# A change to a kernel

A Trainium2 kernel in raw Bass. Each change is traced through the code before it is run; then its result is given, and at the end why.

## The inputs

From the reference program:

~~~python
kernel_name = 'mk_macaron_d1_jaxref_r4_58db85'
~~~

The reference program's inputs, by name, type and shape:

~~~text
L0_attn_hidden_states: float32 [2, 1024, 512]
L0_attn_W_in: float32 [8512, 512]
L0_attn_conv_w: float32 [4352, 1, 4]
L0_attn_conv_b: float32 [4352]
L0_attn_dt_bias: float32 [64]
L0_attn_A_log: float32 [64]
L0_attn_D_param: float32 [64]
L0_attn_norm_w: float32 [4096]
L0_attn_W_out: float32 [512, 4096]
L0_ffn_router_w: float32 [8, 512]
L0_ffn_wg: float32 [8, 512, 256]
L0_ffn_wu: float32 [8, 512, 256]
L0_ffn_wd: float32 [8, 256, 512]
L0_ffn_sg_w: float32 [512, 256]
L0_ffn_sg_b: float32 [256]
L0_ffn_su_w: float32 [512, 256]
L0_ffn_su_b: float32 [256]
L0_ffn_sd_w: float32 [256, 512]
L0_ffn_sd_b: float32 [512]
~~~

## The kernel

This version passes the check below. Parts that the changes do not touch are left out, as marked.

~~~python
from contextlib import ExitStack
import concourse.bass as bass
from concourse import mybir
F32 = mybir.dt.float32
F32R = mybir.dt.float32r
BF16 = mybir.dt.bfloat16
ALU = mybir.AluOpType
ACT = mybir.ActivationFunctionType
AX = mybir.AxisListType
P = 128
D = 512
KT = D // P
BLK = 512
TPB = BLK // P
# ... lines 15 to 27 left out
class LayerNorm:
# ... lines 29 to 61 left out
        T = self.tiles
# ... lines 63 to 83 left out
    def transposes(self, eng, call, tiles):
        T = self.tiles
        for t in tiles:
# ... lines 87 to 89 left out
            for k in range(KT):
                last = eng.transpose(self.psum(t)[:, k, :], self.xn[:, t % 2, k * P:(k + 1) * P],
                                     self.ident)
            last.then_inc(self.s_tr, 1)
# ... lines 94 to 104 left out
def ffn_phase(nc, phase, x, hidden, w, out):
    E, _, I = w["wg"].shape
    IT = I // P
    T = x.shape[1]
# ... lines 109 to 112 left out
    with ctx:
# ... lines 114 to 144 left out
        s_const, s_small, s_route = sem("const"), sem("small"), sem("route")
# ... lines 146 to 156 left out
        def _(sp):
            if hidden is not None:
                rows = hidden.rearrange("a (t p) d -> p a t d", p=P)
                per = rows.shape[2]
                for b in range(NB):
                    a, t = b * TPB // per, b * TPB % per
                    sp.dma_start(x[:, b * TPB:(b + 1) * TPB, :],
                                 rows[:, a, t:t + TPB, :]).then_inc(s_x[b], 16)
            def load(turn, gate, up, down, first=False):
                if not first:
                    sp.wait_ge(s_split, turn * SPLITS - 2)
                sp.dma_start(raw_in[:, 0, :, :], gate.rearrange("(k p) i -> p k i", p=P)).then_inc(s_raw_in, 16)
                sp.dma_start(raw_in[:, 1, :, :], up.rearrange("(k p) i -> p k i", p=P)).then_inc(s_raw_in, 16)
                if not first:
                    sp.wait_ge(s_split, turn * SPLITS)
                sp.dma_start(raw_out[:, :, :], down.rearrange("(k p) d -> p k d", p=P)).then_inc(s_raw_out, 16)
            with nc.allow_non_contiguous_dma(reason="short vectors, once"):
                sp.dma_start(router[:, :, :], w["router_t"].rearrange("(k p) e -> p k e", p=P)).then_inc(s_small, 16)
                sp.dma_start(down_bias[:, :], w["sd_b"].partition_broadcast(P)).then_inc(s_small, 16)
                sp.dma_start(gate_bias[:, :], w["sg_b"].rearrange("(i p) -> p i", p=P)).then_inc(s_small, 16)
                sp.dma_start(up_bias[:, :], w["su_b"].rearrange("(i p) -> p i", p=P)).then_inc(s_small, 16)
            load(0, w["sg_w"], w["su_w"], w["sd_w"], first=True)
            with sp.Fori(0, E) as e:
                load(e + 1, w["wg"][e], w["wu"][e], w["wd"][e])
            if out is not None:
                rows = out.rearrange("a (t p) d -> p a t d", p=P)
                per = rows.shape[2]
                for b in range(NB):
                    a, t = b * TPB // per, b * TPB % per
                    sp.wait_ge(s_acc, (E * NB + b + 1) * TPB)
                    sp.dma_start(rows[:, a, t:t + TPB, :],
                                 x[:, b * TPB:(b + 1) * TPB, :]).then_inc(s_out, 16)
                sp.wait_ge(s_out, 16 * NB)
        @block.gpsimd
        def _(pool):
            build_identity(pool, ident[:, :], s_const, 0)
            pool.memset(one[:, :], 1.0).then_inc(s_const, 1)
            pool.memset(weight[:, E * T:(E + 1) * T], 0.5).then_inc(s_const, 1)
            pool.memset(earlier[:, :, :], 0.0).then_inc(s_const, 1)
            pool.wait_ge(s_const, 5)
            pool.affine_select(out=earlier[:, :, :], in_=earlier[:, :, :], compare_op=ALU.is_ge, fill=1.0,
                               base=0, pattern=[[-1, E], [1, E]], channel_multiplier=0).then_inc(s_const, 1)
            pool.wait_ge(s_small, 64)
# ... lines 200 to 232 left out
        def _(act):
# ... lines 234 to 256 left out
            act.wait_ge(s_small, 64)
# ... lines 258 to 281 left out
        def _(dve):
# ... lines 283 to 309 left out
            dve.wait_ge(s_small, 64)
# ... lines 311 to 316 left out
            dve.wait_ge(s_const, 6)
# ... lines 318 to 353 left out
        def _(pe):
            pe.wait_ge(s_const, 2)
            def inner(unit, turn, parity, b, first=False, tiles=range(IT)):
                c = slice(b * BLK, (b + 1) * BLK)
                for i in tiles:
                    if not first:
                        pe.wait_ge(s_h, unit * IT - IT + i + 1)
                    for j, (bank, done) in enumerate([(p_gate, s_gate), (p_up, s_up)]):
                        if b == 0:
                            pe.wait_ge(s_split, turn * SPLITS + 2 * j + 2)
                        for k in range(KT):
# ... lines 365 to 368 left out
                            last = pe.matmul(bank[:, i, :], wl, xt_hi[:, k, c], start=False,
                                             stop=(k == KT - 1))
                        last.then_inc(done, 1)
            def outer(unit, turn, parity, b, first=False):
# ... lines 373 to 378 left out
                for t in range(TPB):
# ... lines 380 to 382 left out
                    for k in range(IT):
# ... lines 384 to 386 left out
                        last = pe.matmul(p_down[:, t, :], hl, out_hi[:, parity, k, :], start=False,
                                         stop=(k == IT - 1))
                    last.then_inc(s_down, 1)
            def logits_columns(b):
# ... lines 391 to 394 left out
                for k in range(KT):
                    for j, (a, r) in enumerate([(xt_lo, router_lo), (xt_lo, router_hi),
                                                (xt_hi, router_lo), (xt_hi, router_hi)]):
                        last = pe.matmul(p_logits_t, r[:, k, :], a[:, k, c], start=(k == 0 and j == 0),
                                         stop=(k == KT - 1 and j == 3))
                last.then_inc(s_lgt, 1)
            def logits_rows(b):
# ... lines 402 to 404 left out
                for t in range(TPB):
                    last = pe.transpose(p_logits[:, t * E:(t + 1) * E], logits_t[:, t * P:(t + 1) * P],
                                        ident[0:E, 0:E])
                last.then_inc(s_lg, 1)
# ... lines 409 to 434 left out
def mamba_phase(nc, phase, x, batches, w):
    DI, _ = w["out_t"].shape
    HEADS = w["dt_bias"].shape[0]
    HD = DI // HEADS
    N = P
    T = x.shape[1] // batches
    NB = T // TPB
    CT = 2
    GC = CT * P
    GH = GC // HD
    G = DI // GC
    CPB = TPB
    UNITS = G * NB
    TAPS = w["conv_w"].shape[2]
    HALO = TAPS - 1
    CONV_TILES = w["conv_w"].shape[0] // P
# ... lines 451 to 455 left out
    with ctx:
# ... lines 457 to 466 left out
        taps = sb("taps", [P, CONV_TILES, TAPS])
        conv_bias = sb("conv_bias", [P, CONV_TILES])
        skip = sb("skip", [P, DI // P])
        norm_w = sb("norm_w", [P, DI // P])
        dt_bias, decay_rate = sb("dt_bias", [P, HEADS]), sb("decay_rate", [P, HEADS])
# ... lines 472 to 485 left out
        total = sb("total", [P, T, D])
# ... lines 487 to 489 left out
        state, decayed = sb("state", [P, GH, HD]), sb("decayed", [P, GH, HD])
# ... lines 491 to 493 left out
        xdt = sb("xdt", [P, CPB, GH, HD])
        xend = sb("xend", [P, CPB, GH, HD])
        mix = sb("mix", [P, 2, GH, P])
        y = sb("y", [P, CPB, GC])
# ... lines 498 to 509 left out
        p_y, p_st = ps("p_y", [P, 2, GH, HD]), ps("p_st", [P, BLK])
# ... lines 511 to 513 left out
        p_y_flat = p_y[:, :, :, :].rearrange("p a h d -> p (a h d)")
        s_const, s_small, s_rate = sem("const"), sem("small"), sem("rate")
        s_raw_x, s_raw_z, s_raw_out = sem("raw_x"), sem("raw_z"), sem("raw_out")
        s_split_x, s_split_z, s_scaled, s_split_out = (sem("split_x"), sem("split_z"), sem("scaled"),
                                                       sem("split_out"))
        s_dtt, s_dtt_copy = sem("dtt"), sem("dtt_copy")
        s_dt, s_arg, s_u, s_soft, s_cum, s_cumc = (sem("dt"), sem("arg"), sem("u"), sem("soft"), sem("cum"),
                                                   sem("cumc"))
        s_parts, s_last, s_clamp, s_exps, s_partt, s_partc = (sem("parts"), sem("last"), sem("clamp"),
                                                              sem("exps"), sem("partt"), sem("partc"))
        s_brow, s_browc, s_score, s_scorec, s_clear = (sem("brow"), sem("browc"), sem("score"),
                                                       sem("scorec"), sem("clear"))
        s_px, s_pz, s_xtr, s_dec, s_y2, s_st, s_ytr, s_pout = (
            sem("px"), sem("pz"), sem("xtr"), sem("dec"), sem("y2"), sem("st"), sem("ytr"), sem("pout"))
        s_xraw, s_xs, s_zs, s_exp, s_ghi, s_sq = (sem("xraw"), sem("xs"), sem("zs"), sem("exp"),
                                                  sem("ghi"), sem("sq"))
        s_conv, s_skip, s_g, s_glo, s_xdt, s_mix = (sem("conv"), sem("skip"), sem("g"), sem("glo"),
                                                    sem("xdt"), sem("mix"))
        s_car, s_y, s_state, s_acc, s_stage = (sem("car"), sem("y"), sem("state"), sem("acc"),
                                               sem("stage"))
        s_xend, s_decayed, s_sqs, s_min = sem("xend"), sem("decayed"), sem("sqs"), sem("min")
        s_stored, s_cumg = sem("stored"), sem("cumg")
        cum_parts = nc.dram_tensor(f"{phase}_cum_parts", [batches, PARTS, HEADS, T * P], BF16).ap()
        s_var, s_vara, s_root, s_fin, s_add = (sem("var"), sem("vara"), sem("root"), sem("fin"),
                                               sem("add"))
# ... lines 539 to 544 stand in the diff
        FIN_STEPS = 5
        def unit(k, gi, b):
            u = gi * NB + b
            return u + k * UNITS, u + NB + k * CONVS
# ... lines 549 to 564 stand in the diff
                    sp.wait_ge(s_split_x, stream * 4)
                    sp.wait_ge(s_split_z, z_steps)
                sp.dma_start(raw_x[:, :, :], in_t[:, :, bass.ds(x0, GC)]).then_inc(s_raw_x, 16)
                sp.dma_start(raw_z[:, :, 0:n], in_t[:, :, bass.ds(z0, n)]).then_inc(s_raw_z, 16)
            def load_out(n, gi):
                if not isinstance(n, int) or n > 0:
                    sp.wait_ge(s_split_out, n * 4)
                sp.dma_start(raw_out[:, :, :],
                             w["out_t"][bass.ds(gi * GC, GC), :].rearrange("(k p) d -> p k d", p=P)).then_inc(s_raw_out, 16)
            def load_cum(k, gi):
                for a in range(PARTS):
                    sp.dma_start(cum_g[a * GH:(a + 1) * GH, :],
                                 cum_parts[k, a, bass.ds(gi * GH, GH)]).then_inc(s_cumg, 16)
# ... lines 578 to 583 stand in the diff
                    sp.wait_ge(s_partc, k * 2 + a // 2 + 1)
                    part = (cum_hm, cum_l)[a // 2]
                    sp.dma_start(cum_parts[k, a],
                                 part[a % 2 * HEADS:(a % 2 + 1) * HEADS, :]).then_inc(s_stored, 16)
                sp.wait_ge(s_stored, (k + 1) * PARTS * 16)
                load_cum(k, 0)
                with sp.Fori(1, G) as gi:
                    load_in(gi + (sx + 1), gi * GC + X0, gi * 4 + (sz + 2), gi * GC + Z0)
                    sp.wait_ge(s_min, gi * (NB * CPB) + k * UNITS * CPB)
                    load_cum(k, gi)
                    load_out(gi + k * G, gi)
        @block.gpsimd
        def _(pool):
            build_identity(pool, ident[:, :], s_const, 0)
            build_identity(pool, ident16[:, :], s_const, 2)
            pool.memset(causal[:, :], 1.0).then_inc(s_const, 1)
            pool.memset(head_of[:, :], 0.0).then_inc(s_const, 1)
            pool.wait_ge(s_const, 6)
            pool.affine_select(out=causal[:, :], in_=causal[:, :], compare_op=ALU.is_ge, fill=0.0, base=0,
                               pattern=[[1, P]], channel_multiplier=-1).then_inc(s_const, 1)
            for a in range(PARTS):
                pool.affine_select(out=head_of[:, :], in_=head_of[:, :], compare_op=ALU.not_equal, fill=1.0,
                                   base=-a * GH, pattern=[[-1, GH]],
                                   channel_multiplier=1).then_inc(s_const, 1)
                pool.wait_ge(s_const, 8 + a)
            pool.memset(ones[:, :], 1.0).then_inc(s_const, 1)
            pool.memset(one[:, :], 1.0).then_inc(s_const, 1)
            pool.memset(xraw[:, 0, :, 0:HALO], 0.0).then_inc(s_const, 1)
            pool.wait_ge(s_const, 13)
# ... lines 613 to 625 left out
            def split_out(n, ct):
                pool.wait_ge(s_scaled, n * CT + ct + 1)
                split(out_hi[:, ct, :], out_lo[:, ct, :], raw_out[:, ct, :], s_split_out, n * 4 + 2 * ct)
# ... lines 629 to 634 left out
            def decay_x(k, gi, b, j, first=False):
                U, V = unit(k, gi, b)
                pool.wait_ge(s_xdt, U * 2 + j + 1)
                if not first:
                    pool.wait_ge(s_st, U * CPB - CPB + 2 * j + 2)
                c = b * CPB + 2 * j
                pool.tensor_tensor(xend[:, 2 * j:2 * j + 2, :, :], xdt[:, 2 * j:2 * j + 2, :, :],
                                   to_end_g[:, c:c + 2, :].unsqueeze(3).broadcast_to([P, 2, GH, HD]),
                                   ALU.mult).then_inc(s_xend, 1)
            def decay_scores(U, b, c):
                pool.wait_ge(s_exp, U * CPB + c + 1)
                pool.tensor_tensor(mix[:, c % 2, :, :], mix[:, c % 2, :, :],
                                   scores[:, b * CPB + c, :].unsqueeze(1).broadcast_to([P, GH, P]),
                                   ALU.mult).then_inc(s_mix, 1)
            def slot(k, gi, b, first=False, second=False, last=False, group0=False, last_group=False):
                U, V = unit(k, gi, b)
                gn, bn = (gi, 1) if b == 0 else (gi + 1, 0)
                def decay_state(c):
                    if b > 0 or c > 0:
                        pool.wait_ge(s_state, U * CPB + c)
                    pool.tensor_tensor(decayed[:, :, :], state[:, :, :],
                                       exp_last_g[:, b * CPB + c, :].unsqueeze(2).broadcast_to([P, GH, HD]),
                                       ALU.mult).then_inc(s_decayed, 1)
                def next_x(ct):
                    if b == 0 and not last_group:
                        pool.wait_ge(s_px, V * CT + CT + ct + 1)
                        split_x(gi + (k * (G + 1) + 2), ct)
                def next_z(ct):
                    if b == ct and not last_group:
# ... lines 664 to 685 stand in the diff
                next_x(0)
                next_x(1)
                if not last:
                    decay_x(k, gn, bn, 0)
                next_z(0)
                if not last:
                    decay_scores(U + 1, bn, 0)
            def last_squares(k):
                for ct in range(CT):
                    add_squares((k + 1) * UNITS - 1, NB - 1, ct)
            for k in range(batches):
                split_x_base = k * (G + 1)
                if k > 0:
                    pool.wait_ge(s_px, k * CONVS * CT)
                    pool.wait_ge(s_pz, k * UNITS * CT)
                pool.wait_ge(s_raw_z, split_x_base * 16 + 16)
                split(in_hi[:, CT, :, 0:HEADS], in_lo[:, CT, :, 0:HEADS], raw_z[:, :, 0:HEADS],
                      s_split_z, k * (4 * G + 2))
                if k > 0:
                    last_squares(k - 1)
                for ct in range(CT):
                    split_x(split_x_base, ct)
                if k > 0:
                    pool.wait_ge(s_var, k)
                pool.memset(square_sum[:, :], 0.0).then_inc(s_clear, 1)
                for ct in range(CT):
                    pool.wait_ge(s_px, (k * CONVS + NB - 1) * CT + ct + 1)
                    split_x(split_x_base + 1, ct)
                pool.wait_ge(s_dt, k + 1)
                for ct in range(CT):
# ... lines 716 to 730 stand in the diff
                    slot(k, gi, 1)
                slot(k, G - 1, 0, last_group=True)
                slot(k, G - 1, 1, last=True, last_group=True)
# ... lines 734 to 741 stand in the diff
                    act.wait_ge(s_conv, V * (CT * TAPS) - 2 * CT * TAPS + (ct + 1) * TAPS)
                if b > 0:
                    act.activation(xraw[:, b, ct, 0:HALO], xraw[:, b - 1, ct, BLK:BLK + HALO], ACT.Copy)
                act.activation(xraw[:, b, ct, HALO:], p_proj[:, ct, :], ACT.Copy).then_inc(s_xraw, 1)
            def silu_x(V, parity, ct):
                act.wait_ge(s_conv, V * (CT * TAPS) + (ct + 1) * TAPS)
                act.activation(xs[:, parity, ct, :], xs[:, parity, ct, :], ACT.Silu).then_inc(s_xs, 1)
            def silu_z(U, parity, ct, young=False):
                act.wait_ge(s_pz, U * CT + ct + 1)
                if not young:
                    act.wait_ge(s_sqs, U * CT - 2 * CT + ct + 1)
                act.activation(zs[:, parity, ct, :], p_proj[:, ct, :], ACT.Silu).then_inc(s_zs, 1)
            def rms_root(k):
                act.wait_ge(s_vara, k + 1)
                act.activation(root[:, :], var[:, :], ACT.Sqrt).then_inc(s_root, 1)
            def high(U, ct, second=False):
                act.wait_ge(s_g, U * CT + ct + 1)
                if not second:
                    act.wait_ge(s_pout, U * TPB)
                act.activation(g_hi[:, ct, :], g[:, ct, :], ACT.Copy).then_inc(s_ghi, 1)
            def square(U, b, ct):
                act.activation(zs[:, b, ct, :], g[:, ct, :], ACT.Square).then_inc(s_sq, 1)
            def exponents(U, b, c):
                act.wait_ge(s_min, U * CPB + c + 1)
                for h in range(GH):
                    ins = act.activation(mix[:, c % 2, h, :], mix[:, c % 2, h, :], ACT.Exp,
                                         bias=neg_cum_g[:, b * CPB + c, h:h + 1])
                ins.then_inc(s_exp, 1)
            def slot(k, gi, b, first=False, second=False, last=False):
# ... lines 771 to 774 left out
                if not last:
# ... lines 776 to 780 left out
                if not last:
                    raw(V + 1, 1 - b, 1)
                exponents(U, b, 3)
                if not last:
                    for ct in range(CT):
                        silu_x(V + 1, 1 - b, ct)
                    for ct in range(CT):
                        silu_z(U + 1, 1 - b, ct, first)
                    exponents(U + 1, 1 - b, 0)
                    exponents(U + 1, 1 - b, 1)
            for k in range(batches):
                V0 = k * CONVS
                def dt_copy(b):
                    act.wait_ge(s_dtt, k * NB + b + 1)
                    act.activation(dt_t[:, b * BLK:(b + 1) * BLK], p_dt_t[b], ACT.Copy).then_inc(s_dtt_copy, 1)
                if k == 0:
                    for b in range(NB):
                        lns.root(act, k, b)
                lns.high(act, k, range(TPB))
                dt_copy(0)
                lns.high(act, k, range(TPB, TPB + 2))
                raw(V0, 0, 0, first=k == 0)
                lns.high(act, k, range(TPB + 2, T))
                dt_copy(1)
# ... lines 805 to 810 stand in the diff
                    raw(V0 + 1, 1, ct, first=k == 0)
                U0, V_first = unit(k, 0, 0)
                for ct in range(CT):
                    raw(V_first, 0, ct)
                for ct in range(CT):
                    silu_z(U0, 0, ct, True)
                for b in range(NB):
                    for ct in range(CT):
                        act.wait_ge(s_conv, (V0 + b) * (CT * TAPS) + (ct + 1) * TAPS)
                        c = slice(b * BLK, (b + 1) * BLK)
                        act.activation(bc[:, ct, c], bc[:, ct, c], ACT.Silu).then_inc(s_xs, 1)
                act.wait_ge(s_cumc, k + 1)
                act.activation(exp_cum[:, :, :], cum[:, :, :], ACT.Exp).then_inc(s_exps, 1)
                act.wait_ge(s_last, k + 1)
                act.activation(exp_last[:, :, :], p_st[:, :].rearrange("p (t h) -> p t h", t=T),
                               ACT.Exp).then_inc(s_exps, 1)
                act.wait_ge(s_clamp, (k + 1) * 2)
                act.activation(to_end[:, :, :], to_end[:, :, :], ACT.Exp).then_inc(s_exps, 1)
                act.wait_ge(s_partt, k * 2 + 1)
                act.activation(cum_hm[:, :], p_tr[:, :].bitcast(BF16), ACT.Copy).then_inc(s_partc, 1)
                act.wait_ge(s_partt, k * 2 + 2)
                act.activation(cum_l[:, :], p_dec[:, :, :].rearrange("p h c -> p (h c)").bitcast(BF16),
                               ACT.Copy).then_inc(s_partc, 1)
                for j in range(2):
# ... lines 835 to 843 left out
                with act.Fori(1, G - 1) as gi:
                    slot(k, gi, 0)
                    slot(k, gi, 1)
                slot(k, G - 1, 0)
                slot(k, G - 1, 1, last=True)
# ... lines 849 to 857 left out
        def _(dve):
            def conv_step(V, b, ct, tile, dst, i):
                n = V * (CT * TAPS) + ct * TAPS
                src = xraw[:, b, ct, :]
                tap = taps[:, bass.ds(tile, 1), :]
                if i == 0:
                    dve.wait_ge(s_xraw, V * CT + ct + 1)
                    dve.tensor_scalar(dst, src[:, HALO:HALO + BLK], tap[:, 0, HALO:HALO + 1],
                                      conv_bias[:, bass.ds(tile, 1)], ALU.mult, ALU.add).then_inc(s_conv, 1)
# ... lines 867 to 877 left out
            def gate(k, gi, b, first=False):
                U, V = unit(k, gi, b)
                for ct in range(CT):
# ... lines 881 to 884 left out
                    dve.scalar_tensor_tensor(g[:, ct, :], xs[:, b, ct, :], skip[:, bass.ds(gi * CT + ct, 1)],
# ... lines 886 to 896 left out
            def accumulate(U, b, t):
                dve.wait_ge(s_pout, U * TPB + t + 1)
                tile = b * TPB + t
                dve.tensor_tensor(total[:, tile, :], p_out[:, t % 2, :], total[:, tile, :],
                                  ALU.add).then_inc(s_acc, 1)
            def stage(k, gi, first=False):
                heads = bass.ds(gi * GH, GH)
                U, _ = unit(k, gi, 0)
                if not first:
                    dve.wait_ge(s_exp, U * CPB)
                    dve.wait_ge(s_decayed, U * CPB)
                    dve.wait_ge(s_xend, U * 2)
                    dve.wait_ge(s_state, U * CPB)
# ... lines 910 to 913 left out
            def times_dt(k, gi, b, j, first=False):
# ... lines 915 to 917 left out
                if not first:
                    dve.wait_ge(s_y2, U * CPB - CPB + 2 * j + 2)
                    dve.wait_ge(s_xend, U * 2 - 2 + j + 1)
                c = b * CPB + 2 * j
                dve.tensor_tensor(xdt[:, 2 * j:2 * j + 2, :, :],
                                  p_tr[:, :].rearrange("p (c h d) -> p c h d", c=2, h=GH),
                                  dt[:, c:c + 2, heads].unsqueeze(3).broadcast_to([P, 2, GH, HD]),
                                  ALU.mult).then_inc(s_xdt, 1)
            def clamp(k, gi, b, c, first=False):
                U, _ = unit(k, gi, b)
                dve.wait_ge(s_dec, U * CPB + c + 1)
                if not (first and c < 2):
                    dve.wait_ge(s_y2, U * CPB + c - 1)
                cum_s = cum[:, b * CPB + c, bass.ds(gi * GH, GH)]
                dve.tensor_tensor(mix[:, c % 2, :, :], p_dec[:, :, :],
                                  cum_s.unsqueeze(2).broadcast_to([P, GH, P]), ALU.min).then_inc(s_min, 1)
            def slot(k, gi, b, first=False, second=False, last=False, group0=False):
# ... lines 935 to 937 left out
                gp, bp = (gi, 0) if b == 1 else (gi - 1, 1)
                def combine(c):
                    n = U * CPB + c
                    yc = y[:, c, :].rearrange("p (h d) -> p h d", h=GH)
                    dve.wait_ge(s_y2, n + 1)
                    dve.tensor_tensor(yc, p_y[:, 1, :, :],
                                      exp_cum[:, b * CPB + c, heads].unsqueeze(2).broadcast_to([P, GH, HD]),
# ... lines 945 to 948 left out
                                      decayed[:, :, :], ALU.add).then_inc(s_state, 1)
                    dve.wait_ge(s_car, n + 1)
                    dve.tensor_tensor(yc, p_y[:, 0, :, :], yc, ALU.add).then_inc(s_y, 1)
                def conv(ct, steps):
                    if not last:
                        conv_x(k, gn, bn, ct, steps, first)
                def add_out(t):
                    if not first:
                        accumulate(U - 1, bp, t)
                def next_stats(n):
                    if last and k + 1 < batches:
                        layer_norm_of(k + 1)
                        lns.stats(dve, k + 1, n)
                if not first:
                    gate(k, gp, bp, first=second)
                combine(0)
                clamp(k, gi, b, 2)
                if not first:
                    gate_low(U - 1)
                conv(0, (0, 1))
                next_stats(0)
                combine(1)
                conv(0, (2,))
                clamp(k, gi, b, 3)
# ... lines 973 to 979 stand in the diff
                combine(3)
                if not last:
                    if b == 1:
# ... lines 983 to 989 stand in the diff
                else:
                    add_out(3)
                    times_dt(k, gn, bn, 1)
                    clamp(k, gn, bn, 1)
            def scale_out(k, gi):
                for ct in range(CT):
                    dve.wait_ge(s_raw_out, (gi + k * G) * 16 + 16)
                    dve.tensor_scalar(raw_out[:, ct, :], raw_out[:, ct, :],
                                      norm_w[:, bass.ds(gi * CT + ct, 1)], None, ALU.mult).then_inc(s_scaled, 1)
            def layer_norm_of(k):
                lns.x_tile = lambda t: x[:, k * T + t, :]
            def mean_square(k):
                dve.wait_ge(s_var, k + 1)
                dve.tensor_scalar(var[:, :], p_var.rearrange("p (t a) -> p t a", a=2)[:, :, 0],
                                  1.0 / DI, RMS_EPS, ALU.mult, ALU.add).then_inc(s_vara, 1)
            def finish(k):
                dve.wait_ge(s_root, k + 1)
                refine_rsqrt(dve, link(dve, s_fin, k * FIN_STEPS), rstd[:, :], root[:, :], var[:, :], tmp[:, :])
# ... lines 1008 to 1015 stand in the diff
            for k in range(batches):
                lns.normalise(dve, k, 0)
                if k > 0:
                    for t in range(TPB):
                        accumulate(k * UNITS - 1, NB - 1, t)
# ... lines 1021 to 1026 stand in the diff
                v = dt[:, :, :]
                u, a, m = (x_.rearrange("p (t h) -> p t h", t=T) for x_ in work)
                step = link(dve, s_arg, k * 4)
                dve.wait_ge(s_dt, k + 1)
                step(dve.tensor_tensor(v, p_y_flat.rearrange("p (t h) -> p t h", t=T),
                                       dt_bias[:, :].unsqueeze(1).broadcast_to([P, T, HEADS]), ALU.add))
                step(dve.tensor_scalar(a, v, -1.0, None, ALU.mult))
                step(dve.tensor_tensor(a, a, v, ALU.min))
                step(dve.tensor_scalar(m, v, 0.0, None, ALU.max))
                for ct in range(CT):
                    for i in range(TAPS):
                        conv_bc(0, ct, i)
                dve.wait_ge(s_u, k + 1)
                step = link(dve, s_soft, k * SOFT_STEPS)
                q, r = a, v
                step(dve.tensor_scalar(r, u, 2.0, None, ALU.add))
                step(dve.reciprocal(r, r))
                step(dve.tensor_tensor(u, u, r, ALU.mult))
                step(dve.tensor_tensor(q, u, u, ALU.mult))
                step(dve.tensor_scalar(r, q, 1.0 / 21, None, ALU.mult))
                for n, c in enumerate((19, 17, 15, 13, 11, 9, 7, 5, 3)):
                    if n > 0:
                        dve.wait_ge(s_soft, k * SOFT_STEPS + 5 + n)
                    dve.scalar_tensor_tensor(r, r, 1.0 / c, q, ALU.add, ALU.mult).then_inc(s_soft, 1)
                    if n < CT * TAPS:
# ... lines 1052 to 1056 left out
                dve.wait_ge(s_rate, 1)
                step(dve.scalar_tensor_tensor(u, v, -1.0, decay_rate[:, :].unsqueeze(1).broadcast_to([P, T, HEADS]),
                                              ALU.mult, ALU.mult))
                conv_x(k, 0, 0, 0, (0, 1), True)
                dve.wait_ge(s_cum, k + 1)
                dve.tensor_copy(cum[:, :, :], p_y_flat.rearrange("p (t h) -> p t h", t=T)).then_inc(s_cumc, 1)
                conv_x(k, 0, 0, 0, (2,), True)
                dve.wait_ge(s_cumc, k + 1)
                step(dve.memset(part_l[:, :, 1, :], 0.0))
                step(dve.tensor_copy(part_hm[:, :, 0, :], cum[:, :, :]))
                step(dve.tensor_tensor(a, cum[:, :, :], part_hm[:, :, 0, :], ALU.subtract))
                dve.tensor_copy(part_hm[:, :, 1, :], a).then_inc(s_parts, 1)
                conv_x(k, 0, 0, 0, (3,), True)
                dve.wait_ge(s_parts, k * 2 + 1)
                dve.tensor_tensor(part_l[:, :, 0, :], a, part_hm[:, :, 1, :], ALU.subtract).then_inc(s_parts, 1)
                dve.wait_ge(s_last, k + 1)
                step = link(dve, s_clamp, k * 2)
                dve.wait_ge(s_exps, k * 3 + 2)
                step(dve.tensor_tensor(to_end[:, :, :], p_st[:, :].rearrange("p (t h) -> p t h", t=T),
                                       cum[:, :, :], ALU.subtract))
                step(dve.tensor_scalar(to_end[:, :, :], to_end[:, :, :], 0.0, None, ALU.min))
                for j in range(2):
                    dve.wait_ge(s_score, k * 2 + j + 1)
                    dve.tensor_tensor(scores[:, 4 * j:4 * j + 4, :], p_out[:, j, :].rearrange("p (t l) -> p t l", t=4),
# ... lines 1081 to 1097 stand in the diff
                    slot(k, gi, 1)
                slot(k, G - 1, 0)
                slot(k, G - 1, 1, last=True)
                U = (k + 1) * UNITS - 1
                gate(k, G - 1, NB - 1)
                gate_low(U)
            for t in range(TPB):
                accumulate(batches * UNITS - 1, NB - 1, t)
            mean_square(batches - 1)
            finish(batches - 1)
        @block.tensor
        def _(pe):
            def project(bank, piece, b):
                c = slice(b * BLK, (b + 1) * BLK)
                for kk in range(KT):
                    pe.matmul(bank, in_hi[:, piece, kk, :], xt_lo[:, kk, c], start=(kk == 0), stop=False)
                    pe.matmul(bank, in_hi[:, piece, kk, :], xt_hi[:, kk, c], start=False, stop=False)
                    last = pe.matmul(bank, in_lo[:, piece, kk, :], xt_hi[:, kk, c], start=False,
                                     stop=(kk == KT - 1))
                return last
            def project_x(k, gi, b, ct, first=False):
                U, V = unit(k, gi, b)
                if first:
                    pe.wait_ge(s_xraw, V * CT - CT + ct + 1)
                else:
                    pe.wait_ge(s_zs, U * CT - CT + ct + 1)
                if b == 0:
                    pe.wait_ge(s_split_x, (gi + (k * (G + 1) + 1)) * 4 + 2 * ct + 2)
                project(p_proj[:, ct, :], ct, b).then_inc(s_px, 1)
            def project_z(k, gi, b, ct):
                U, V = unit(k, gi, b)
                pe.wait_ge(s_xraw, V * CT + ct + 1)
                if b == 0:
                    pe.wait_ge(s_split_z, gi * 4 + (k * (4 * G + 2) + 2 * ct + 4))
                project(p_proj[:, ct, :], CT + ct, b).then_inc(s_pz, 1)
            def project_out(k, gi, b, tiles):
                U, _ = unit(k, gi, b)
                for t in tiles:
                    if t == 0:
                        pe.wait_ge(s_glo, U * CT + CT)
                        if b == 0:
                            pe.wait_ge(s_split_out, (gi + k * G) * 4 + 4)
                    if t >= 2:
                        pe.wait_ge(s_acc, U * TPB + t - 1)
                    c = slice(t * P, (t + 1) * P)
                    for ct in range(CT):
                        pe.matmul(p_out[:, t % 2, :], g_hi[:, ct, c], out_lo[:, ct, :], start=(ct == 0), stop=False)
                        pe.matmul(p_out[:, t % 2, :], g_hi[:, ct, c], out_hi[:, ct, :], start=False, stop=False)
                        last = pe.matmul(p_out[:, t % 2, :], g_lo[:, ct, c], out_hi[:, ct, :], start=False,
                                         stop=(ct == CT - 1))
                    last.then_inc(s_pout, 1)
# ... lines 1149 to 1160 left out
            def spread(k, gi, b, c, first=False):
                U, V = unit(k, gi, b)
                if not (first and c == 0):
                    pe.wait_ge(s_min, U * CPB + c)
                if b == 0 and c == 0:
                    pe.wait_ge(s_cumg, gi * (PARTS * 16) + (k * G + 1) * (PARTS * 16))
                s = (b * CPB + c) * P
# ... lines 1168 to 1171 left out
            def slot(k, gi, b, first=False, last=False):
                U, V = unit(k, gi, b)
                gn, bn = (gi, 1) if b == 0 else (gi + 1, 0)
                gp, bp = (gi, 0) if b == 1 else (gi - 1, 1)
                def recur(c):
                    s = (b * CPB + c) * P
                    if not (first and c == 0):
                        pe.wait_ge(s_y, U * CPB + c)
                        pe.wait_ge(s_state, U * CPB + c)
                    pe.wait_ge(s_mix, U * CPB + c + 1)
                    if c % 2 == 0:
                        pe.wait_ge(s_xdt, U * 2 + c // 2 + 1)
                    pe.matmul(p_y[:, 1, :, :], bc[:, 1, s:s + P], state[:, :, :], start=True, stop=True)
                    for h in range(GH):
                        mm = pe.matmul(p_y[:, 0, h, :], mix[:, c % 2, h, :], xdt[:, c, h, :], start=True, stop=True)
                    mm.then_inc(s_y2, 1)
                    if c % 2 == 0:
                        pe.wait_ge(s_xend, U * 2 + c // 2 + 1)
                    pe.matmul(p_st[:, 0:GC], b_rows[:, b * CPB + c, :],
                              xend[:, c, :, :].rearrange("p h d -> p (h d)"), start=True,
                              stop=True).then_inc(s_st, 1)
                def columns(ct):
                    if ct == 0:
                        pe.wait_ge(s_y, U * CPB + CPB)
                    if not first:
                        pe.wait_ge(s_acc, U * TPB - 1 + ct)
                    for c in range(CPB):
                        mm = pe.transpose(p_out[:, ct, c * P:(c + 1) * P],
                                          y[:, c, ct * P:(ct + 1) * P], ident[:, :])
                    mm.then_inc(s_ytr, 1)
                recur(0)
                if not last:
                    project_x(k, gn, bn, 0)
                spread(k, gi, b, 2)
                recur(1)
# ... lines 1207 to 1222 stand in the diff
                    spread(k, gn, bn, 1)
                columns(1)
            def mean_square(k):
                pe.wait_ge(s_sqs, (k + 1) * UNITS * CT)
                pe.wait_ge(s_acc, (k + 1) * UNITS * TPB)
                for t in range(T):
                    mm = pe.matmul(p_var[:, 2 * t:2 * t + 2], square_sum[:, t * P:(t + 1) * P], ones[:, :],
                                   start=True, stop=True)
                mm.then_inc(s_var, 1)
            pe.wait_ge(s_const, 13)
            for k in range(batches):
                V0 = k * CONVS
                def dt_columns(b):
                    pe.wait_ge(lns.s_lo, k * T + (b + 1) * TPB)
                    if b == 0:
                        pe.wait_ge(s_split_z, k * (4 * G + 2) + 2)
                    c = slice(b * BLK, (b + 1) * BLK)
                    for kk in range(KT):
                        for j, (a, ww) in enumerate([(xt_lo, in_hi), (xt_hi, in_lo), (xt_hi, in_hi)]):
                            mm = pe.matmul(p_dt_t[b], ww[:, CT, kk, 0:HEADS], a[:, kk, c],
                                           start=(kk == 0 and j == 0), stop=(kk == KT - 1 and j == 2))
                    mm.then_inc(s_dtt, 1)
                def project_bc(b, ct):
                    if b == 0:
                        pe.wait_ge(s_split_x, k * (G + 1) * 4 + 2 * ct + 2)
# ... lines 1248 to 1253 left out
                else:
                    lns.transposes(pe, k, range(2))
                    project_out(k - 1, G - 1, NB - 1, (0,))
                    lns.transposes(pe, k, range(2, TPB))
                    project_out(k - 1, G - 1, NB - 1, (1,))
                    dt_columns(0)
                    project_out(k - 1, G - 1, NB - 1, (2, 3))
# ... lines 1261 to 1310 left out
                with pe.Fori(1, G - 1) as gi:
                    slot(k, gi, 0)
                    slot(k, gi, 1)
                slot(k, G - 1, 0)
                slot(k, G - 1, 1, last=True)
            project_out(batches - 1, G - 1, NB - 1, range(TPB))
# ... lines 1317 to 1325 left out
_MAMBA = ["conv_w", "conv_b", "dt_bias", "A_log", "D_param", "norm_w"]
# ... lines 1327 to 1346 left out
~~~

## The check

Each version is built for the chip and then run in the instruction-level simulator with its race detector on. The run must end, and the outputs must be finite and agree with the reference within bounds. A version can fail by a data race, a semaphore race, a deadlock, NaN or inf, wrong values, a read of memory that it has not written, or a refusal by the build. The simulator fills memory that was never written with NaN and refuses most reads of bytes that still belong to an earlier tile.

## Change 1, to the kernel above

~~~diff
--- before.py
+++ after.py
@@ -539,6 +539,7 @@
         lns = LayerNorm(nc, ctx, sem, T, None, xt_hi, xt_lo, ident[:, :],
                         lambda t: (p_y_flat, p_st[:, :])[t % 2].rearrange("p (k c) -> p k c", k=KT),
                         xn=y[:, :, :].rearrange("p c d -> p (c d)").rearrange("p (a d) -> p a d", a=2))
+        CLEARS = 1 + CPB
         CONVS = UNITS + NB
         SMALL = 16 * (5 + P // HD)
         SOFT_STEPS = 20
@@ -549,16 +550,6 @@
         block = ctx.enter_context(nc.Block())
         @block.sync
         def _(sp):
-            with nc.allow_non_contiguous_dma(reason="short vectors, once"):
-                sp.dma_start(taps[:, :, :], w["conv_w"].rearrange("(j p) a k -> p j (a k)", p=P)).then_inc(s_small, 16)
-                sp.dma_start(conv_bias[:, :], w["conv_b"].rearrange("(j p) -> p j", p=P)).then_inc(s_small, 16)
-                sp.dma_start(norm_w[:, :], w["norm_w"].rearrange("(j p) -> p j", p=P)).then_inc(s_small, 16)
-                per = P // HD
-                d = w["D_param"].rearrange("(j a) -> a j", a=per)
-                for a in range(per):
-                    sp.dma_start(skip[a * HD:(a + 1) * HD, :], d[a].partition_broadcast(HD)).then_inc(s_small, 16)
-                sp.dma_start(dt_bias[:, :], w["dt_bias"].partition_broadcast(P)).then_inc(s_small, 16)
-                sp.dma_start(decay_rate[:, :], w["A_log"].partition_broadcast(P)).then_inc(s_small, 16)
             in_t = w["in_t"].rearrange("(k p) c -> p k c", p=P)
             def load_in(stream, x0, z_steps, z0, n=GC):
                 if not isinstance(stream, int) or stream > 0:
@@ -578,6 +569,17 @@
             for k in range(batches):
                 sx, sz = k * (G + 1), k * (4 * G + 2)
                 load_in(sx, B0, sz, DT0, HEADS)
+                if k == 0:
+                    with nc.allow_non_contiguous_dma(reason="short vectors, once"):
+                        sp.dma_start(taps[:, :, :], w["conv_w"].rearrange("(j p) a k -> p j (a k)", p=P)).then_inc(s_small, 16)
+                        sp.dma_start(conv_bias[:, :], w["conv_b"].rearrange("(j p) -> p j", p=P)).then_inc(s_small, 16)
+                        sp.dma_start(norm_w[:, :], w["norm_w"].rearrange("(j p) -> p j", p=P)).then_inc(s_small, 16)
+                        per = P // HD
+                        d = w["D_param"].rearrange("(j a) -> a j", a=per)
+                        for a in range(per):
+                            sp.dma_start(skip[a * HD:(a + 1) * HD, :], d[a].partition_broadcast(HD)).then_inc(s_small, 16)
+                        sp.dma_start(dt_bias[:, :], w["dt_bias"].partition_broadcast(P)).then_inc(s_small, 16)
+                        sp.dma_start(decay_rate[:, :], w["A_log"].partition_broadcast(P)).then_inc(s_small, 16)
                 load_in(sx + 1, X0, sz + 2, Z0)
                 load_out(k * G, 0)
                 for a in range(PARTS):
@@ -664,22 +666,34 @@
                         pool.wait_ge(s_pz, (U - b) * CT + CT + ct + 1)
                         split_z(gi + (k * (G + 1) + 3), gi * 4 + (k * (4 * G + 2) + 6), ct)
                 def this_out(ct):
-                    if b == 1 and not group0:
+                    if first:
+                        split_out(gi + k * G, ct)
+                    elif b == 1 and not group0:
                         if ct == 0:
                             pool.wait_ge(s_pout, U * TPB - TPB)
                         split_out(gi + k * G, ct)
+                def clear(c):
+                    if first:
+                        if k > 0:
+                            pool.wait_ge(s_add, k * T)
+                        n = T // CPB
+                        pool.memset(total[:, c * n:(c + 1) * n, :], 0.0).then_inc(s_clear, 1)
                 decay_state(0)
                 decay_scores(U, b, 1)
+                clear(0)
                 next_z(1)
                 decay_x(k, gi, b, 1, first)
                 decay_state(1)
                 decay_scores(U, b, 2)
+                clear(1)
                 this_out(0)
                 decay_state(2)
                 decay_scores(U, b, 3)
+                clear(2)
                 if not first:
                     add_squares(U - 1, 1 - b, 0, second)
                 decay_state(3)
+                clear(3)
                 if not first:
                     add_squares(U - 1, 1 - b, 1)
                 this_out(1)
@@ -716,15 +730,10 @@
                     split_z(split_x_base + 2, k * (4 * G + 2) + 2, ct)
                 if k > 0:
                     pool.wait_ge(s_pout, k * UNITS * TPB)
-                for ct in range(CT):
-                    split_out(k * G, ct)
                 decay_x(k, 0, 0, 0, first=True)
                 decay_scores(k * UNITS, 0, 0)
                 slot(k, 0, 0, first=True)
-                if k > 0:
-                    pool.wait_ge(s_add, k * T)
-                pool.memset(total[:, :, :], 0.0).then_inc(s_clear, 1)
-                pool.wait_ge(s_clear, (k + 1) * 2)
+                pool.wait_ge(s_clear, (k + 1) * CLEARS)
                 slot(k, 0, 1, second=True, group0=True)
                 with pool.Fori(1, G - 1) as gi:
                     slot(k, gi, 0)
@@ -734,8 +743,6 @@
             last_squares(batches - 1)
         @block.scalar
         def _(act):
-            act.wait_ge(s_small, SMALL)
-            act.activation(decay_rate[:, :], decay_rate[:, :], ACT.Exp).then_inc(s_rate, 1)
             def raw(V, b, ct, first=False):
                 act.wait_ge(s_px, V * CT + ct + 1)
                 if not first:
@@ -805,6 +812,9 @@
                 if k > 0:
                     rms_root(k - 1)
                 raw(V0, 0, 1, first=k == 0)
+                if k == 0:
+                    act.wait_ge(s_small, SMALL)
+                    act.activation(decay_rate[:, :], decay_rate[:, :], ACT.Exp).then_inc(s_rate, 1)
                 act.wait_ge(s_arg, (k + 1) * 4)
                 act.activation(work[0], work[1], ACT.Exp).then_inc(s_u, 1)
                 for ct in range(CT):
@@ -973,7 +983,11 @@
                 conv(0, (3,))
                 conv(1, (0, 1))
                 next_stats(1)
+                if last:
+                    add_out(0)
                 combine(2)
+                if last:
+                    add_out(1)
                 conv(1, (2, 3))
                 if b == 0 and not group0:
                     scale_out(k, gi)
@@ -983,7 +997,7 @@
                         stage(k, gn)
                     times_dt(k, gn, bn, 0)
                     clamp(k, gn, bn, 0)
-                for t in range(CPB - 1):
+                for t in range(2 if last else 0, CPB - 1):
                     add_out(t)
                 if last:
                     add_out(3)
@@ -1008,8 +1022,6 @@
                 for t in range(T):
                     dve.scalar_tensor_tensor(x[:, k * T + t, :], total[:, t, :], rstd[:, t:t + 1],
                                              x[:, k * T + t, :], ALU.mult, ALU.add).then_inc(s_add, 1)
-            dve.wait_ge(s_small, SMALL)
-            dve.wait_ge(s_const, 13)
             layer_norm_of(0)
             for b in range(NB):
                 lns.stats(dve, 0, b)
@@ -1021,6 +1033,9 @@
                 lns.normalise(dve, k, 1)
                 if k > 0:
                     mean_square(k - 1)
+                else:
+                    dve.wait_ge(s_small, SMALL)
+                    dve.wait_ge(s_const, 13)
                 V0 = k * CONVS
                 def conv_bc(b, ct, i):
                     conv_step(V0 + b, b, ct, DI // P + ct, bc[:, ct, b * BLK:(b + 1) * BLK], i)
@@ -1081,17 +1096,17 @@
                                       causal[:, :].unsqueeze(1).broadcast_to([P, 4, P]),
                                       ALU.mult).then_inc(s_scorec, 1)
                 conv_x(k, 0, 0, 1, range(TAPS), True)
-                scale_out(k, 0)
                 dve.wait_ge(s_exps, k * 3 + 3)
                 stage(k, 0, first=True)
                 times_dt(k, 0, 0, 0, first=True)
                 clamp(k, 0, 0, 0, first=True)
                 times_dt(k, 0, 0, 1, first=True)
                 clamp(k, 0, 0, 1, first=True)
+                scale_out(k, 0)
                 if k > 0:
                     finish(k - 1)
                 slot(k, 0, 0, first=True, group0=True)
-                dve.wait_ge(s_clear, (k + 1) * 2)
+                dve.wait_ge(s_clear, (k + 1) * CLEARS)
                 slot(k, 0, 1, second=True)
                 with dve.Fori(1, G - 1) as gi:
                     slot(k, gi, 0)
@@ -1207,16 +1222,22 @@
                 if not last:
                     project_x(k, gn, bn, 1)
                 spread(k, gi, b, 3)
+                if last:
+                    project_out(k, gp, bp, (0,))
                 recur(2)
-                if not last:
+                if last:
+                    project_out(k, gp, bp, (1,))
+                else:
                     project_z(k, gn, bn, 0)
                 recur(3)
-                if not last:
+                if last:
+                    project_out(k, gp, bp, (2, 3))
+                else:
                     project_z(k, gn, bn, 1)
                     rows(k, gn, bn, 0)
                     spread(k, gn, bn, 0)
-                if not first:
-                    project_out(k, gp, bp, range(TPB))
+                    if not first:
+                        project_out(k, gp, bp, range(TPB))
                 columns(0)
                 if not last:
                     rows(k, gn, bn, 1)
~~~

### Trace

1. The hunks in order.
 - `CLEARS = 1 + CPB` is added, a count for `s_clear`.
 - The small-vector DMAs (`taps`, `conv_bias`, `norm_w`, `skip`, `dt_bias`, `decay_rate`, on `s_small`) move behind the first `load_in`, for k == 0 only.
 - Pool slot: `this_out` gains a `first` branch, and `clear(c)` zeroes `total` in four pieces (`s_clear`, `s_add`).
 - Pool batch body: the up-front `split_out` pair and the whole `memset(total)` go, and the wait becomes `(k + 1) * CLEARS`.
 - ACT: the `s_small` wait and the `decay_rate` Exp move behind `raw(V0, 0, 1)`.
 - DVE slot: in the last slot `add_out(0)` moves before `combine(2)`, `add_out(1)` moves after it, and the tail loop starts at 2.
 - DVE start: the waits on `s_small` and `s_const` move behind `lns.normalise(dve, 0, 1)`.
 - DVE: `scale_out(k, 0)` moves behind the first clamps, and the `s_clear` wait changes.
 - PE slot: in the last slot `project_out` is split as (0,), (1,), (2, 3) around `recur(2)` and `recur(3)`. Bank `p_out`, semaphores `s_pout`, `s_acc`, `s_glo`, `s_split_out`.

2. Small loads. Can SP stall before issuing them? `load_in(0, ...)` has integer stream 0, so it skips its waits, and the small DMAs follow with no wait between. The next `load_in(1, ...)` waits for `s_split_x >= 4`, which Pool produces from `raw_x` without `s_small`. The readers are ACT's Exp on `decay_rate` (after `act.wait_ge(s_small, SMALL)`) and DVE's uses of `taps`, `dt_bias`, `norm_w`. The printed DVE uses come after the `else:` branch with `dve.wait_ge(s_small, SMALL)`. All increments are summed to SMALL = 16·(5 + P // HD), and the DMAs number 3 + per + 2. That closes, for printed lines; the bodies of `lns.stats` and `lns.normalise` are left out.

3. The ACT move. Is Exp of `decay_rate` issued before DVE needs it? DVE waits `s_rate >= 1` after the softplus steps. ACT issues the Exp before its `s_arg` wait, and its own `s_small` wait needs only SP. No loop arises.

4. `s_clear`. Per batch there is one increment from `square_sum` and four from `clear(0..3)`, in total 5 = CLEARS for CPB = 4. After batch 0 the count is 5, which both waits use. `n = T // CPB`; since NB = T // TPB and the slots use b = 0 and 1, T is 8 and n is 2, so the pieces are tiles 0–1, 2–3, 4–5, 6–7, all of `total`. The first `accumulate` of a batch is in DVE's slot(k, 0, 1), which comes after `dve.wait_ge(s_clear, (k + 1) * CLEARS)`. For k > 0 each `clear` waits `s_add >= k * T`, and `finish(k - 1)` precedes DVE's first slot, so the old `total` is read before it is zeroed. Closed.

5. `split_out` in the first slot. `this_out(0)` runs after `decay_scores(U, b, 2)` and waits `s_scaled`. DVE issues `scale_out(k, 0)` before slot 0, so it does not depend on Pool's later work. `out_hi` is free for k > 0 by `pool.wait_ge(s_pout, k * UNITS * TPB)`. The consumer is `project_out(k, 0, 0)` in PE's slot(k, 0, 1), which waits `s_split_out >= k*G*4 + 4`. `this_out(1)` comes after `decay_state(3)`, which needs DVE's `combine(2)` and through it PE's `recur(2)` of slot(k, 0, 0); that slot is `first`, and it runs no `project_out`. Fine here.

6. The last slot, by hand: k = 0, gi = G-1, b = 1, U = UNITS-1 = 2G-1. On PE, `gp, bp = (gi, 0)`, so `project_out(k, G-1, 0, (0,))` belongs to unit U-1. The PE queue now reads `recur(0)`, `spread(2)`, `recur(1)`, `spread(3)`, `project_out(0)`, `recur(2)`, `project_out(1)`, `recur(3)`, `project_out(2, 3)`, `columns(0)`.
 Its waits at t = 0 are `pe.wait_ge(s_glo, U * CT + CT)` for unit U-1, which DVE's `gate_low(U - 1)` gives after `clamp 2`, and, because b == 0 there, `pe.wait_ge(s_split_out, (gi + k * G) * 4 + 4)` = (G-1)·4 + 4 = 4G.
 Who brings `s_split_out` to 4G?

7. The producer of that count. `split(..., s_split_out, n * 4 + 2 * ct)` with n = G-1: the base for ct = 1 is 4(G-1) + 2, so 4G is reached only when `split_out(G-1, 1)` finishes. Group G-1 is split in Pool's `slot(k, G - 1, 1, last=True, last_group=True)` by the `elif b == 1 and not group0` branch; `group0` is false there. Neither the `first` branch nor the earlier slots split n = G-1, since Fori covers gi 1 to G-2.
 In that slot Pool issues `this_out(0)` before `decay_state(2)`, but `this_out(1)` only after `decay_state(3)`, the second `add_squares` and `clear(3)` (empty here).

8. What `decay_state(3)` waits on. With c = 3: `pool.wait_ge(s_state, U * CPB + 3)`. DVE's `combine(c)` increments `s_state` once each, so this needs `combine(0)`, `combine(1)` and `combine(2)` of unit U. `combine(2)` begins with `dve.wait_ge(s_y2, n + 1)` for n = U·4 + 2, so it needs `s_y2 >= 4U + 3`. That third increment of the unit comes from `mm.then_inc(s_y2, 1)` in PE's `recur(2)`.
 `recur(2)` is queued behind `project_out(0)`, and the Trainium skill's tensor engine page says matmuls start and complete in program order, with only the weight load pulled ahead; a wait in the stream holds what follows.
 The ring: PE at `s_split_out >= 4G` → Pool at `s_state >= 4U + 3` → DVE `combine(2)` → PE `recur(2)` behind the first wait.

9. Can anything else break it? DVE has in addition `add_out(0)` before `combine(2)`, waiting `s_pout >= (U-1)*4 + 1` from the blocked `project_out(0)`: a second ring through the same place. In the old order `project_out` followed `recur(3)`, so `recur(2)` freed `combine(2)`, then Pool. Middle trips keep the old order in the `else` branch, so the Fori slots run. The stop comes in the last slot of batch 0 on any schedule.

10. The other last-slot waits, briefly. t = 2 needs `s_acc` at 4(U-1) + 1, given by `add_out(0)`; t = 3 needs 4(U-1) + 2, given by `add_out(1)` after `combine(2)`. `columns(0)` waits `4U - 1`, met by `add_out(2)`. Those counts would agree; only the `s_split_out` dependence does not.

11. Weighing. The relocated loads, the clears and the first split are ordered by printed waits. The early `project_out` closes a cycle of PE, Pool and DVE independent of timing. No earlier fault is shown by the printed lines, so the run is expected to stop in the last slot of the first batch.

Verdict before the run: it deadlocks (chance of passing: 3 in 100).

### Result

The version deadlocked.

~~~text
DeadlockException: Deadlock detected!
simulate(): machine quiescent with 20 timeline(s) still parked — deadlock:
  Core 0: PE waits for PL, PL waits for DVE, DVE waits for PE.
  The program has branches, so an instruction said to be still to come may never run.
  Core 0: PE is stuck at I-8143 (Matmult, kernel.py:1159): mamba_split_out (Sem143) is 62 and must be >= 64. PL I-3405 (TensorTensor, kernel.py:617) 
~~~

## Trying a fix

Steps 6 to 8 found it: PE's wait for `mamba_split_out` >= 64 is 4G with G = 16; 62 means `this_out(0)` has finished and `this_out(1)` has not. The text is cut inside PE's entry, at its words on PL. A repair must split both halves before `decay_state(3)`, in the last slot.

~~~diff
--- before.py
+++ after.py
@@ -688,4 +688,6 @@
                 clear(1)
                 this_out(0)
+                if last:
+                    this_out(1)
                 decay_state(2)
                 decay_scores(U, b, 3)
@@ -697,5 +699,6 @@
                 if not first:
                     add_squares(U - 1, 1 - b, 1)
-                this_out(1)
+                if not last:
+                    this_out(1)
                 next_x(0)
                 next_x(1)
~~~

Both halves now need only `s_scaled` from the slot before and the `s_pout` wait in `this_out(0)`, which covers both halves of `out_hi` and `out_lo`. So `s_split_out` reaches 64 without `recur(2)`, and `project_out(0)` frees `add_out(0)` and `combine(2)`. The split counts keep their order. The remaining risk is a second fault at the batch boundary or in the left-out ACT and LayerNorm lines; step 10's counts otherwise close. Chance of passing: 83 in 100.

The patched version passed the check.

The run confirms that the last-slot deadlock is gone; the patched version was not run on a chip. The patch cures it and keeps the early `project_out`, but `decay_state(2)` now follows the second split. "A repair must" is too strong: moving `project_out` back behind `recur(3)` and the early adds back behind `combine(3)` could also break the cycle, at the change's expense. Moving `project_out` alone would not, since `add_out(0)` would still hold `combine(2)`. "Need only" is false: both splits still queue behind `decay_scores(U, b, 2)`, which waits on `s_exp`.

## Why change 1 failed

The deciding rule is the one of step 8: each queue is held at its waits in program order, and the Trainium skill's tensor engine page states that order for matmuls. Before the change Pool had the same late `this_out(1)`, but `project_out` came after `recur(3)` and `add_out(0)` after `combine(3)`, which together protected it. The skill's page on debugging hangs lists unsatisfiable waits as a cause, so a chip would hang too (not run).

The trace in hindsight. The verdict before the run was right. Steps 7 and 8 decided it, and they hold. Step 2 lists too few readers: DVE also reads `conv_bias`, `skip` and `decay_rate`, in the printed lines behind the same `s_small` wait, so its conclusion for printed lines stands. By the code DVE parks first at `add_out(0)`, the second ring of step 9, since that line precedes `combine(2)`; the ring of step 8 stands behind it. The patched version keeps `add_out(0)` there, and the early `this_out(1)` breaks both rings. Its pass supports the counts of step 10 in the simulator.

To carry over. When a consumer is moved earlier on an in-order queue, find the last increment its wait needs, then check that neither that increment's producer nor anything queued before it depends, directly or through other queues, on work now behind the moved wait. Count every part of a split result, not only the first.
